# A change to a kernel

A Trainium2 kernel in raw Bass. Each change is traced through the code before it is run; then its result is given, and at the end why.

## The inputs

From the reference program:

~~~python
kernel_name = 'mk_adaln_d1_jaxref_r2_5b31fd'
~~~

The reference program's inputs, by name, type and shape:

~~~text
L0_attn_x: float32 [4, 2048, 512]
L0_attn_Wq: float32 [512, 512]
L0_attn_bq: float32 [512]
L0_attn_Wk: float32 [512, 512]
L0_attn_bk: float32 [512]
L0_attn_Wv: float32 [512, 512]
L0_attn_bv: float32 [512]
L0_attn_Wo: float32 [512, 512]
L0_attn_bo: float32 [512]
L0_ffn_w_gate: float32 [1408, 512]
L0_ffn_w_up: float32 [1408, 512]
L0_ffn_w_down: float32 [512, 1408]
L0_c: float32 [4, 512]
L0_wmod: float32 [512, 3072]
~~~

## The kernel

This version passes the check below. Parts that the changes do not touch are left out, as marked.

~~~python
from contextlib import ExitStack
import concourse.bass as bass
from concourse import mybir
ALU = mybir.AluOpType
ACT = mybir.ActivationFunctionType
AX = mybir.AxisListType
F32 = mybir.dt.float32
F16 = mybir.dt.float16
I32 = mybir.dt.int32
U32 = mybir.dt.uint32
P = 128
B, L, D = 4, 2048, 512
H, HD = 16, 32
BH = B * H
TOP = L // 5
NQ = TOP + TOP % 2
QT = -(-NQ // P)
# ... lines 18 to 31 left out
W_UP = 16.0
F_UP = 64.0
H_UP = 16.0
O_UP = 64.0
# ... lines 36 to 41 left out
def need(eng, sem, value):
    if isinstance(value, int) and value <= 0:
        return
    eng.wait_ge(sem, value)
# ... lines 46 to 52 left out
class Memory:
# ... lines 54 to 59 left out
    def sem(self, name):
        self.used.append(self.nc.alloc_semaphore(name))
        return self.used[-1]
    def sems(self, name, n):
        return [self.sem(f"{name}{k}") for k in range(n)]
    def clear_sems(self):
        self.nc.clear_and_free_semaphores(self.used)
def queries(nc, keep, io, scratch, con, proj, h_hi, h_lo):
# ... lines 68 to 72 left out
    with ExitStack() as stack:
# ... lines 74 to 94 left out
        c_loaded, wmod_loaded, bq_loaded = keep.sem("c_loaded"), keep.sems("wmod_loaded", 2), keep.sem("bq_loaded")
        proj_loaded, proj_hi, proj_lo = keep.sems("proj_loaded", 4), keep.sem("proj_hi"), keep.sem("proj_lo")
# ... lines 97 to 99 left out
        x_loaded = keep.sems("x_loaded", 3)
# ... lines 101 to 104 left out
        h_stored = keep.sems("h_stored", 2)
        q_ready, q_done, q_stored = keep.sem("q_ready"), keep.sem("q_done"), keep.sems("q_stored", 2)
# ... lines 107 to 112 left out
        with nc.Block() as block:
# ... lines 114 to 158 left out
            def _(pool):
# ... lines 160 to 165 left out
                def inverse_deviation(n):
# ... lines 167 to 172 left out
                    pool.tensor_tensor(shift[:, :], mv[:, :, 0], rstd[:, :], ALU.mult).then_inc(var_eps, 1)
                    pool.wait_ge(var_eps, n * 3 + 3)
                    pool.tensor_scalar(shift[:, :], shift[:, :], -1.0, None, ALU.mult).then_inc(rstd_done, 1)
# ... lines 176 to 189 left out
            def _(ve):
# ... lines 191 to 201 left out
                def low_of_weights(k):
                    ve.wait_ge(proj_hi, 2 * k + 2)
                    ve.scalar_tensor_tensor(out=proj[k][1][:, :, :], in0=wt[k % 2][:, :, :], scalar=W_UP,
                                            in1=proj[k][0][:, :, :], op0=ALU.mult, op1=ALU.subtract).then_inc(proj_lo, 1)
                def take_queries(n, t):
# ... lines 207 to 210 left out
                    ve.scalar_tensor_tensor(out=q32[n % 2][:, t, :], in0=mm[t][:, :], scalar=1.0 / W_UP, in1=bq[:, :],
                                            op0=ALU.mult, op1=ALU.add).then_inc(q_done, 1)
# ... lines 213 to 250 left out
            def _(act):
                def high_of_weights(k, half):
                    act.wait_ge(proj_loaded[k], 16)
                    part = slice(half * KC // 2, (half + 1) * KC // 2)
                    act.activation(proj[k][0][:, part, :], wt[k % 2][:, part, :], ACT.Copy, scale=W_UP).then_inc(proj_hi, 1)
                def center(n):
                    act.wait_ge(rstd_done, n + 1)
                    for t in range(TB):
                        last = act.activation(xt[n % 3][:, t, :], xt[n % 3][:, t, :], ACT.Identity, bias=shift[:, t:t + 1],
                                              scale=rstd[:, t:t + 1])
                    last.then_inc(xhat_done, 1)
                def modulate(n, chunks):
# ... lines 263 to 265 left out
                    for c in chunks:
                        act.wait_ge(h_turned, n * KC + c + 1)
                        act.activation(h32[:, c, :], tp[c % 2][:, :], ACT.Identity, bias=con["modT"][:, 0, c, b:b + 1],
                                       scale=con["modT"][:, 1, c, b:b + 1]).then_inc(h_done, 1)
                        if c % 2 == 1:
# ... lines 271 to 274 left out
                            act.activation(h_hi[n % 2][:, c - 1:c + 1, :], h32[:, c - 1:c + 1, :], ACT.Copy)\
# ... lines 276 to 280 left out
                def take_norms(n):
                    act.wait_ge(nrm_turned, n + 1)
                    need(act, nrm_stored, n * 16)
                    act.activation(nrmT[:, :], nps[0:H, :], ACT.Copy).then_inc(nrmT_done, 1)
# ... lines 285 to 402 left out
def keys_values(nc, keep, io, scratch, con, proj, h_hi, h_lo, early, ahead):
# ... lines 404 to 408 left out
    W = L // 2
# ... lines 410 to 429 left out
    LOAD_IN = {{3: 2, ONE_BANK: 11, ONE_BANK + 1: 14}.get(k, HALF_OF[k - 2] + 1): k for k in range(2, UNITS)}
# ... lines 431 to 434 left out
    with ExitStack() as stack:
# ... lines 436 to 441 left out
        spare = m.sb("t_spare", [P, 3 * W], F32)
# ... lines 443 to 449 left out
        f_src = [m.sb("f_src", [P, FF], F32), spare[:, 0:FF], m.sb("t_r", [P, W], F32)]
        f_amax, f_scale, f_inv = (m.sb(f"f_{k}", [P, FF // BLK], F32) for k in ("amax", "scale", "inv"))
# ... lines 452 to 454 left out
        f_hi, f_lo = ([m.sb(f"f_{k}", [P, FC, P], F16),
                       spare[:, FF + at:FF + at + FF // 2].bitcast(F16).rearrange("p (c n) -> p c n", n=P)]
                      for k, at in (("hi", 0), ("lo", FF // 2)))
        nrm, a, e = (spare[:, k * W:(k + 1) * W] for k in range(3))
# ... lines 459 to 487 left out
        h_in = keep.sems("h_in", 2)
# ... lines 489 to 491 left out
        wmod_in, mod2_ready, mod2_step, mod2_done, mod_stored = (
            keep.sems("wmod_in", 2), keep.sem("mod2_ready"), keep.sem("mod2_step"), keep.sem("mod2_done"), keep.sem("mod_stored"))
        f_loaded, f_step, f_read, f_done = keep.sems("f_loaded", 2), keep.sem("f_step"), keep.sem("f_read"), keep.sem("f_done")
        f_turned, fhi_done, flo_done, f_stored = (keep.sem("f_turned"), keep.sem("fhi_done"), keep.sem("flo_done"),
                                                  keep.sems("f_stored", 2))
# ... lines 497 to 501 left out
        summed, taken, list_moved, list_in, list_turned = (keep.sem("l_summed"), keep.sem("l_taken"), keep.sem("l_moved"),
# ... lines 503 to 534 left out
        def unit_at(s, g):
            return UNIT_IN.get((s * GROUPS + g) // KC)
        def last_unit(s, g):
            return UNIT_IN.get((s * GROUPS + g) // KC - 1)
        def turned_unit(s, g):
            return UNIT_IN.get((s * GROUPS + g) // KC - 2)
        with nc.Block() as block:
            @block.sync
            def _(sp):
                def load_unit(i):
                    t, loaded = source_of(i), f_loaded[i % 2]
# ... lines 546 to 549 left out
                    if is_down(i):
                        sp.dma_start(t[:, :], down_rows[i - GATE_UNITS]).then_inc(loaded, 16)
                    else:
                        sp.dma_start(t[:, 0:D], gate_rows[i]).then_inc(loaded, 16)
                        sp.dma_start(t[:, D:2 * D], up_rows[i]).then_inc(loaded, 16)
# ... lines 555 to 572 left out
                def next_unit(s, g):
                    i = LOAD_IN.get((s * GROUPS + g) // KC)
# ... lines 575 to 609 left out
                def load_key_rows(tiles, sems, h):
                    for k, part in enumerate((0, 1, 0)):
                        sp.dma_start(tiles[h][k * HD:(k + 1) * HD, :], scratch["k"][part, 0, h * HD:(h + 1) * HD, :]).then_inc(sems[h], 16)
                for s in range(BLOCKS):
# ... lines 614 to 632 left out
                    if s * GROUPS < max(SUM_AT) <= (s + 1) * GROUPS:
                        sp.wait_ge(taken, PARTS)
# ... lines 635 to 653 left out
            def _(pool):
# ... lines 655 to 658 left out
                def scale_unit(i):
                    n = columns(i)
                    pool.wait_ge(f_read, i + 1)
                    pool.tensor_tensor(blocks(f_quant[:, 0:n]), blocks(f_quant[:, 0:n]), per_block(f_scale[:, 0:n // BLK], n // BLK),
                                       ALU.mult).then_inc(f_done, 1)
# ... lines 664 to 680 left out
            def _(ve):
                def quantise(i, step):
# ... lines 683 to 685 left out
                    amax, scale, inv = f_amax[:, 0:nb], f_scale[:, 0:nb], f_inv[:, 0:nb]
# ... lines 687 to 692 left out
                    elif step == 1:
                        need(ve, f_done, i)
                        ve.tensor_scalar(scale, amax, 1.0 / 6.0, 1e-12, ALU.mult, ALU.max).then_inc(f_step, 1)
                    elif step == 2:
                        ve.reciprocal(inv, scale).then_inc(f_step, 1)
                    elif step == 3:
                        ve.scalar_tensor_tensor(out=blocks(src), in0=blocks(src), scalar=TIE_DOWN,
                                                in1=per_block(inv, nb), op0=ALU.mult, op1=ALU.mult).then_inc(f_step, 1)
                    elif step == 4:
                        ve.tensor_scalar(mg.bitcast(I32), src.bitcast(I32), EXP_BITS, None, ALU.bitwise_and).then_inc(f_step, 1)
                    elif step == 5:
                        ve.tensor_scalar(mg, mg, 1.0, ROUND, ALU.max, ALU.mult).then_inc(f_step, 1)
# ... lines 705 to 709 left out
                def low_of_unit(i):
                    n = columns(i)
                    ve.wait_ge(fhi_done, i + 1)
                    ve.scalar_tensor_tensor(out=f_rows[1][:, 0:n], in0=f_quant[:, 0:n], scalar=F_UP, in1=f_rows[0][:, 0:n],
                                            op0=ALU.mult, op1=ALU.subtract).then_inc(flo_done, 1)
                def take_mod(n):
# ... lines 716 to 723 left out
                    else:
# ... lines 725 to 728 left out
                        ve.scalar_tensor_tensor(out=mag[lanes, :], in0=raw[lanes, :], scalar=-1.0, in1=raw[lanes, :],
                                                op0=ALU.mult, op1=ALU.max).then_inc(mod2_step, 1)
                        ve.wait_ge(mod2_step, at + 3)
                        ve.tensor_scalar(mag[lanes, :], mag[lanes, :], 0.25, 2.0, ALU.max, ALU.mult).then_inc(mod2_step, 1)
                        ve.wait_ge(mod2_step, at + 4)
                        ve.tensor_tensor(out, sgn[lanes, :], mag[lanes, :], ALU.mult).then_inc(mod2_done, 1)
# ... lines 735 to 742 left out
                def keep_trial(k):
                    ve.wait_ge(summed_up, k + 1)
                    ve.tensor_scalar(enough[:, :], c_ps[:, 0:1], float(TOP), None, ALU.is_ge).then_inc(pick_step, 1)
                    ve.wait_ge(pick_step, k + 1)
                    ve.copy_predicated(best[:, :], enough[:, :], trial[:, :]).then_inc(settled, 1)
                def rank(g):
                    lim = best[:, :].bitcast(F32)
                    if g == 0:
# ... lines 751 to 755 left out
                        ve.tensor_tensor_scan(r[:, :], ones[:, :], e[:, :], 0.0, ALU.mult, ALU.add).then_inc(counted, 1)
                    elif g == 3:
                        ve.wait_ge(offset_ready, 1)
                        ve.tensor_scalar(left[:, :], c_ps[:, 1:2], -1.0, float(TOP), ALU.mult, ALU.add).then_inc(pick_step, 1)
# ... lines 760 to 762 left out
                        ve.scalar_tensor_tensor(out=e[:, :], in0=r[:, :], scalar=left[:, :], in1=e[:, :], op0=ALU.is_le,
                                                op1=ALU.mult).then_inc(pick_step, 1)
# ... lines 765 to 767 left out
                        ve.tensor_tensor_scan(r[:, :], ones[:, :], a[:, :], 0.0, ALU.mult, ALU.add).then_inc(counted, 1)
                    elif g == 6:
                        ve.wait_ge(offset_ready, 2)
                        ve.scalar_tensor_tensor(out=r[:, :], in0=r[:, :], scalar=c_ps[:, 3:4], in1=a[:, :], op0=ALU.add,
                                                op1=ALU.mult).then_inc(pick_step, 1)
# ... lines 773 to 791 left out
                def mark_high(p):
# ... lines 793 to 797 left out
                    ve.tensor_tensor(row_at[p % 2][:, :, :, :], row_at[p % 2][:, :, :, :],
                                     row[:, :, :].unsqueeze(2).to_broadcast([P, TILES, HIGH, QH]), ALU.mult).then_inc(marked, 1)
# ... lines 800 to 809 left out
                def rows_of_tokens():
                    ve.wait_ge(list_turned, 1)
                    turned = c_ps[:, 0:QT * BH].rearrange("p (t h) -> p t h", h=BH)
                    ve.scalar_tensor_tensor(out=con["chosen"][:, 0:QT - 1, :], in0=turned[:, 0:QT - 1, :], scalar=float(H),
                                            in1=base[:, :].unsqueeze(1).to_broadcast([P, QT - 1, BH]), op0=ALU.mult, op1=ALU.add).then_inc(early["listed"], 1)
                    ve.scalar_tensor_tensor(out=con["chosen"][0:LOW, QT - 1, :], in0=turned[0:LOW, QT - 1, :], scalar=float(H),
                                            in1=base[0:LOW, :], op0=ALU.mult, op1=ALU.add).then_inc(early["listed"], 1)
                def top_of_chunk(j):
# ... lines 818 to 820 left out
                    else:
                        ve.tensor_reduce(early["top_last"][:, :], c_ps[:, :], AX.X, ALU.max, negate=True).then_inc(warm_max, 1)
                        ve.wait_ge(warm_max, j + 1)
                        ve.tensor_scalar(early["by_group"][:, :], early["group"][:, :], early["top_last"][:, 0:1], None, ALU.mult)\
# ... lines 825 to 834 left out
                def first_head(w):
                    if w in (-6, -4):
                        u = (w + 6) // 2
                        ve.wait_ge(taken, PARTS)
# ... lines 839 to 846 left out
                ve.memset(v32[:, :, :, HD:VCOLS], 1.0 / O_UP).then_inc(ones_set, 1)
# ... lines 848 to 866 left out
                for s in range(BLOCKS):
                    for g in range(GROUPS):
# ... lines 869 to 872 left out
                        for unit, step in STEPS_AT.get(at, ()):
# ... lines 874 to 891 left out
            def _(act):
                def high_of_unit(i):
# ... lines 894 to 896 left out
                    act.activation(f_rows[0][:, 0:n], f_quant[:, 0:n], ACT.Copy, scale=F_UP).then_inc(fhi_done, 1)
                def take_sums(p):
                    act.wait_ge(summed, p + 1)
                    act.activation(blocks_of[:, p, :, :], g_ps[p % 2][0:HIGH * QH, 0:LOW * QH].rearrange("p (l h) -> p h l", h=QH),
                                   ACT.Copy).then_inc(taken, 1)
                def first_head(w):
                    if w in (0, 16):
                        u = w // 16
                        act.wait_ge(early["q_turned"], u + 1)
                        act.activation(early["q_max"][u][:, :], c_ps[0:KROWS, 0:NQ], ACT.Copy).then_inc(warm_taken, 1)
                    elif w == 15:
                        act.wait_ge(warm_rows, 1)
                        act.wait_ge(warm_copied, 1)
                        act.activation(early["q_exp"][0][KROWS:KROWS + 2, :], c_ps[0:2, 0:NQ], ACT.Copy).then_inc(warm_taken, 1)
                def take_values(s, t):
# ... lines 912 to 914 left out
                    act.activation(v32[:, :, t, 0:HD], heads_of(mm[t][:, :]), ACT.Copy, scale=1.0 / W_UP).then_inc(v_done, 1)
                act.wait_ge(bias_loaded, 32)
                for s in range(BLOCKS):
                    for g in range(GROUPS):
                        at = s * GROUPS + g
                        if g < KC:
# ... lines 921 to 923 left out
                            act.activation(k32[:, g, :], mm[g][:, :], ACT.Identity, bias=bk[:, g:g + 1],
                                           scale=1.0 / W_UP).then_inc(k_done, 1)
                        if g == KC:
                            act.wait_ge(k_done, s * KC + KC)
                            need(act, k_stored, s * 32)
                            act.activation(k_hi[:, :, :], k32[:, :, :], ACT.Copy).then_inc(khi_done, 1)
# ... lines 930 to 940 left out
            def _(pe):
# ... lines 942 to 988 left out
                def list_sums(p):
# ... lines 990 to 992 left out
                    need(pe, taken, p - 1)
# ... lines 994 to 1062 left out
def attend(nc, keep, scratch, con, ffn, early, ahead, shared, banks, then):
# ... lines 1064 to 1078 left out
    PROJECT_AT = {5: (-2, 0, False), 7: (-2, 1, True), 1: (-3, 2, True), 3: (-3, 3, False)}
    CHUNKS_AT = {0: ((1, 3), (1, 4)), 2: ((1, 5), (1, 6)), 4: ((2, 0),), 6: ((2, 1), (2, 2))}
    with ExitStack() as stack:
# ... lines 1082 to 1088 left out
        at_o = PB * PER * NQ
        o32 = shared[0:OROWS, at_o:at_o + QT * P]
        bo = early["bo"]
        o_odd = m.sb("o_odd", [P, QT, VCOLS], F32)
        o_both = m.sb("o_both", [P, QT, VCOLS], F32)
        o_inv = m.sb("o_inv", [P, QT], F32)
        o_div = m.sb("o_div", [P, QT, HD], F32)
        o_split = m.sb("o_split", [P, QT, KROWS], F16)
        oT = [m.sb(f"oT{u}", [KROWS, NQ], F16) for u in range(2)]
        wo_head = [m.sb(f"wo_head{u}", [KROWS, D], F16) for u in range(2)]
        token = m.sb("token", [P, QT, BH], U32)
        bv_head = [m.sb(f"bv_head{u}", [P, HD], F32) for u in range(2)]
        o_tile = [[part[:, 2 * t:2 * t + 2, :].rearrange("p c d -> p (c d)").bitcast(F32) for t in range(QT)]
                  for part in ffn["dn"]]
        ps_max, ps_exp, ps_out, ps_misc = banks[0:2], *banks[2:5]
# ... lines 1104 to 1110 stand in the diff
                                                   keep.sem("top_done"))
        rows_ready, rows_done = keep.sem("rows_ready"), keep.sem("rows_done")
        group_step, top_gathered = keep.sem("group_step"), keep.sem("top_gathered")
        s_ready, p_done, pv_done = keep.sem("s_ready"), keep.sem("p_done"), keep.sem("pv_done")
        qexp_done = keep.sem("qexp_done")
        o_done, o_turned, o_step, o_divided = (keep.sem("o_done"), keep.sem("o_turned"), keep.sem("o_step"),
                                               keep.sem("o_divided"))
        o_stored = keep.sems("o_stored", QT)
        o_zeroed = con["o_zeroed"]
        ahead.clear_sems()
        wo = then["wo"]
        o_rows = scratch["o"].rearrange("b l d -> (b l) d")
        o_blocks = scratch["o"].rearrange("b (j t p) d -> b j p t d", t=TB, p=P)
        v_d = scratch["v"].rearrange("b h p t r -> (b h) p t r")
        k_d = [scratch["k"][part].rearrange("b (h r) l -> (b h) r l", r=HD) for part in range(2)]
        def rows_of(t, total=NQ):
            return min(P, total - t * P)
# ... lines 1128 to 1137 left out
        def has(i, d):
            return not isinstance(i, int) or 0 <= i + d < BH
        with nc.Block() as block:
            @block.sync
            def _(sp):
                f_front, f_run = then["sync"](sp, o_divided, o_stored)
                def load_wo(h):
                    need(sp, o_proj, (h - 1) * QT)
# ... lines 1146 to 1165 left out
                def slot(i, u):
# ... lines 1167 to 1176 left out
                    if i == FRONT_IN:
                        for t in range(QT):
                            sp.wait_ge(o_stored[t], 16 * H)
                        f_front()
                    load_bv(i)
                    if i >= 1:
                        load_wo(i - 1)
                sp.wait_ge(token_set, 3)
                for i in range(BH):
                    slot(i, i % 2)
                load_wo(BH - 1)
                f_run()
            def in_turn(i, u, d):
                h = i + d
                if isinstance(i, int):
                    return (h // 2 + 1) * 16
                return (h + (2 - (u + d) % 2)) * 8
            @block.gpsimd
            def _(pool):
# ... lines 1196 to 1202 stand in the diff
                            if h % H == 0:
                                pool.wait_ge(o_zeroed, 16 * (L // N) * (h // H + 1))
                        pool.indirect_dma_start(o_rows, bass.IndirectOffsetOnAxis(ap=token[0:n, t, h:h + 1], axis=0),
                                                o_tile[h % 2][t][0:n, :], None, compute_op=ALU.add).then_inc(o_stored[t], 16)
                pool.wait_ge(token_set, 3)
                for h in range(BH):
                    if h >= 3:
                        cut_queries(pool, early, h)
                    if 1 <= h < BH - 2:
                        fetch_queries(pool, scratch, con, early, h + 2)
                    if h >= 6:
                        scatter(h - 6)
                f_constants, f_residual, f_modulate, f_scale_h, f_run = then["gpsimd"](pool)
                f_constants()
                scatter(BH - 6)
# ... lines 1218 to 1232 left out
            def _(ve):
                ve.memset(ps_out[:, :], 0.0).then_inc(o_pad, 1)
# ... lines 1235 to 1238 left out
                ve.tensor_scalar(early["bv"][:, :], early["bv"][:, :], O_UP, None, ALU.mult).then_inc(token_set, 1)
                f_hidden, f_moments, f_normalise, f_quantise, f_low_of_x, f_run = then["vector"](ve)
                def max_chunk(h, u, c):
                    t, half = c // 2, c % 2
                    ve.wait_ge(max_ready, h * CH + c + 1)
                    ps = ps_max[(u + c) % 2]
# ... lines 1245 to 1247 left out
                    else:
                        ve.tensor_reduce(top_last[:, :], ps[:, 0, :], AX.X, ALU.max, negate=True).then_inc(max_done, 1)
                        ve.wait_ge(max_done, h * CH + CH)
                        need(ve, top_gathered, h)
                        ve.tensor_scalar(by_group[:, :], group[:, :], top_last[:, 0:1], None, ALU.mult).then_inc(group_step, 1)
                def top_rows(h):
                    ve.tensor_reduce(top1[:, 0:QT - 1], top[:, :, :], AX.X, ALU.min).then_inc(top_step, 1)
                    ve.wait_ge(top_gathered, h + 1)
                    ve.tensor_reduce(top1[0:Q_LAST, QT - 1:QT], ps_misc[0:Q_LAST, 0:4], AX.X, ALU.min).then_inc(top_step, 1)
                    ve.wait_ge(top_step, h * 3 + 2)
                    need(ve, rows_ready, h)
                    ve.tensor_copy(top_parts[:, :, 0], top1[:, :]).then_inc(top_step, 1)
                    ve.wait_ge(top_step, h * 3 + 3)
                    ve.tensor_tensor(top_parts[:, :, 1], top1[:, :], top_parts[:, :, 0], ALU.subtract).then_inc(top_done, 1)
                def queries_again(h, u):
# ... lines 1263 to 1268 stand in the diff
                    ve.tensor_copy(oT[u][:, :], bank[0:KROWS, 0:NQ]).then_inc(o_back_taken, 1)
                def divide(h, u, bank, loaded):
                    ve.wait_ge(o_turned, h + 1)
                    turned = bank[:, 0:QT * OROWS].rearrange("p (t r) -> p t r", r=OROWS)
                    ve.tensor_copy(o_odd[:, :, :], turned[:, :, VTILE:OROWS]).then_inc(o_step, 1)
                    ve.wait_ge(o_step, h * 5 + 1)
                    ve.tensor_tensor(o_both[:, :, :], turned[:, :, 0:VCOLS], o_odd[:, :, :], ALU.add).then_inc(o_step, 1)
                    ve.wait_ge(o_step, h * 5 + 2)
                    ve.reciprocal(o_inv[:, :], o_both[:, :, HD]).then_inc(o_step, 1)
                    ve.wait_ge(o_step, h * 5 + 3)
                    need(ve, o_cut, h)
                    ve.tensor_tensor(o_div[:, :, :], o_both[:, :, 0:HD],
                                     o_inv[:, :].unsqueeze(2).to_broadcast([P, QT, HD]), ALU.mult).then_inc(o_divided, 1)
                    ve.wait_ge(o_divided, h + 1)
                    ve.wait_ge(bv_in[u], loaded)
# ... lines 1284 to 1294 left out
                    ve.sem_inc(top_step, 3)
                    ve.sem_inc(top_done, 1)
                    ve.sem_inc(qexp_done, 1)
                    for c in range(EARLY):
                        max_chunk(1, 1, c)
                def slot(i, u):
                    for k in range(STEPS):
                        if k == GATHER_AT and has(i, 1):
                            top_rows(i + 1)
                        for d, c in CHUNKS_AT.get(k, ()):
                            if has(i, d):
                                max_chunk(i + d, (u + d) % 2, c)
                        if k == TURN_AT and has(i, -1):
                            divide(i - 1, 1 - u, ps_misc, in_turn(i, u, -1))
                        if k == OUT_AT and has(i, 1):
# ... lines 1310 to 1315 stand in the diff
                        f_quantise(0)
                        f_moments(1, 1)
# ... lines 1318 to 1328 stand in the diff
            def _(act):
                scale = HD ** -0.5
                f_high_of_x, f_gate, f_run = then["scalar"](act)
                def take_queries(h, u):
                    act.wait_ge(q_turned, h + 1)
                    need(act, max_ready, h * CH - CH)
                    need(act, qexp_done, h - 1)
                    act.activation(q_max[u][:, :], ps_misc[0:KROWS, 0:NQ], ACT.Copy).then_inc(qsel_done, 1)
                def take_top(h, u):
                    act.wait_ge(rows_ready, h + 1)
                    need(act, s_ready, h * STEPS - STEPS)
                    act.activation(q_exp[u][KROWS:KROWS + 2, :], ps_misc[0:2, 0:NQ], ACT.Copy).then_inc(rows_done, 1)
                def exponentials(i, k):
                    act.wait_ge(s_ready, i * STEPS + k + 1)
                    need(act, pv_done, i * STEPS + k - PB + 1)
                    act.activation(p32[k % PB][:, :, :], ps_exp[:, :, 0:NQ], ACT.Exp, bias=con["p_bias"][:, 0:1],
                                   scale=scale).then_inc(p_done, 1)
                def take_output(h):
                    act.wait_ge(pv_done, h * STEPS + STEPS)
                    need(act, o_turned, h)
                    act.activation(o32[:, 0:NQ], ps_out[0:OROWS, 0:NQ], ACT.Copy).then_inc(o_done, 1)
                def take_rows(h, u, t, bank):
# ... lines 1351 to 1357 stand in the diff
                    act.wait_ge(o_pad, 2)
                def slot(i, u):
                    for k in range(STEPS):
                        exponentials(i, k)
                        if k == QUERIES_AT and has(i, 2):
                            take_queries(i + 2, u)
                        if k == OUT_AT and has(i, -1):
                            take_output(i - 1)
                        if k == ROWS_AT and has(i, 1):
# ... lines 1367 to 1386 stand in the diff
            def _(pe):
                f_turn_x, f_gate_up, f_run = then["tensor"](pe, o_taken)
                def turn_queries(h, u):
                    pe.wait_ge(q_cut, h + 1)
                    if isinstance(h, int) and h < 2:
                        need(pe, qsel_done, h)
# ... lines 1393 to 1399 stand in the diff
                                         start=True, stop=True)
                    last.then_inc(q_turned, 1)
                def scores_for_max(h, u, c, loaded):
                    t, half = c // 2, c % 2
                    if c == 0:
                        pe.wait_ge(km_in[u], loaded * 3)
# ... lines 1406 to 1412 stand in the diff
                            at = half * HALF + s * 512
                            last = pe.matmul(ps[:, s, :], q_max[u][:, t * P:(t + 1) * P], k_max[u][:, at:at + 512],
                                             start=True, stop=True)
                    else:
                        for j in range(4):
                            last = pe.matmul(ps[j * HD:j * HD + Q_LAST, 0, :], q_max[u][:, t * P:NQ],
                                             k_max[u][:, j * QUARTER:(j + 1) * QUARTER], start=True, stop=True)
                    last.then_inc(max_ready, 1)
                def gather_last(h):
                    pe.wait_ge(group_step, h + 1)
                    if isinstance(h, int):
                        pe.wait_ge(qsel_done, min(h + 2, BH))
                        if h == BH - 1:
                            pe.wait_ge(rows_done, h)
                    else:
# ... lines 1428 to 1430 left out
                    pe.matmul(ps_misc[0:HD, 0:4], same_row[:, :], by_group[:, :], start=True, stop=True).then_inc(top_gathered, 1)
                def rows(h):
# ... lines 1433 to 1435 left out
                    for t in range(QT):
                        n = rows_of(t)
                        last = pe.matmul(ps_misc[0:2, t * P:t * P + n], top_parts[0:n, t, :], con["ident16"][0:n, 0:n],
                                         start=True, stop=True)
                    last.then_inc(rows_ready, 1)
                def scores(i, u, k, loaded):
                    if k == 0:
                        pe.wait_ge(ke_in[u], loaded * 3)
# ... lines 1444 to 1450 left out
                def weigh(i, u, k, loaded):
                    if k == 0:
                        pe.wait_ge(v_in[u], loaded)
                        need(pe, o_done, i)
                    pe.wait_ge(p_done, i * STEPS + k + 1)
                    for s in range(PER):
                        t, at = k * PER + s, s * VTILE
                        last = pe.matmul(ps_out[at:at + VCOLS, 0:NQ], v_tok[u][:, t, :], p32[k % PB][:, s, :], start=k == 0,
                                         stop=k == STEPS - 1)
                    last.then_inc(pv_done, 1)
                def turn_output(h, bank):
                    pe.wait_ge(o_done, h + 1)
                    if isinstance(h, int) and h >= BH - 2:
                        if h == BH - 2:
                            pe.wait_ge(rows_done, BH)
                            pe.wait_ge(o_back_taken, BH - 2)
                    else:
                        pe.wait_ge(top_step, h * 3 + 8)
                    for t in range(QT):
# ... lines 1470 to 1489 stand in the diff
                    if has(i, d):
                        h = i + d
                        if k == 1 and has(i, 2):
                            pe.wait_ge(qsel_done, i + 3)
                        if k == 7 and has(i, 1):
# ... lines 1495 to 1502 stand in the diff
                    pe.sem_inc(rows_ready, 1)
                    for c in range(EARLY):
                        scores_for_max(1, 1, c, 16)
                    pe.wait_ge(o_pad, 2)
                def slot(i, u):
                    for k in range(STEPS):
                        scores(i, u, k, in_turn(i, u, 0))
                        if k == 1 and has(i, -1):
                            weigh(i - 1, 1 - u, STEPS - 2, None)
                            project_in_turn(i, u, k)
                            weigh(i - 1, 1 - u, STEPS - 1, None)
                        elif k > 1 and k % 2 == 1:
                            if k < STEPS - 1:
                                project_in_turn(i, u, k)
                            weigh(i, u, k - 3, in_turn(i, u, 0))
                            if k == STEPS - 1:
                                project_in_turn(i, u, k)
                            weigh(i, u, k - 2, in_turn(i, u, 0))
                        if k == GATHER_AT and has(i, 1):
                            gather_last(i + 1)
                        if k == ROWS_AT and has(i, 1):
                            rows(i + 1)
                        for n, (d, c) in enumerate(CHUNKS_AT.get(k, ())):
                            if has(i, d):
                                scores_for_max(i + d, (u + d) % 2, c, in_turn(i, u, d))
# ... lines 1528 to 1557 stand in the diff
    vec = {k: keep.sb(f"vec_{k}", [P, B, D], F32) for k in ("ga", "sb", "cb")}
    vec["gb"] = shared[:, 0:B * D].rearrange("p (b d) -> p b d", b=B)
    late = [shared[:, B * D + k * D:B * D + (k + 1) * D] for k in range(5)]
    half = keep.sb("f_half", [P, 1], F32)
    least = keep.sb("f_least", [P, FF // BLK], F32)
    xt = [keep.sb(f"f_x{u}", [P, D], F32) for u in range(2)]
    a_in = [keep.sb(f"a_in{u}", [P, D], F32) for u in range(2)]
    xn2, mg2 = (early["bridge"][0][:, k * FF:(k + 1) * FF] for k in range(2))
    xq2, hid = (early["bridge"][1][:, k * FF:(k + 1) * FF] for k in range(2))
    y, z = (t[:, 2 * FF:2 * FF + D] for t in early["bridge"])
    x2 = [keep.sb(f"x2_{k}", [P, D], F32) for k in range(2)] + late[3:5]
    stats = keep.sb("f_stats", [P, 6], F32)
    mv = keep.sb("f_mv", [P, 2], F32)
    rstd = keep.sb("f_rstd", [P, 1], F32)
    h = keep.sb("f_h", [P, D], F32)
    am1, sc1, in1 = (keep.sb(f"q1_{k}", [P, D // BLK], F32) for k in ("amax", "scale", "inv"))
# ... lines 1574 to 1577 left out
    am2, sc2, in2 = (keep.sb(f"q2_{k}", [P, FF // BLK], F32) for k in ("amax", "scale", "inv"))
# ... lines 1579 to 1586 left out
    fx_in, fa_in = keep.sems("fx_in", 2), keep.sems("fa_in", 2)
# ... lines 1588 to 1595 left out
    d_ready, z_done, res_done, out_done = keep.sem("d_ready"), keep.sem("z_done"), keep.sem("res_done"), keep.sems("out_done", 2)
# ... lines 1597 to 1623 left out
    def has(t, d):
        return not isinstance(t, int) or 0 <= t + d < NT
    def block_units(ve, t, n, src, am, sc, inv, xn, step, free, sign=1.0):
# ... lines 1627 to 1631 left out
        ve.scalar_tensor_tensor(out=sc[:, :], in0=am[:, :], scalar=1.0 / 6.0, in1=least[:, 0:nb], op0=ALU.mult,
# ... lines 1633 to 1636 left out
        ve.scalar_tensor_tensor(out=blocks(xn[:, :]), in0=blocks(src[:, :]), scalar=sign * TIE_DOWN,
                                in1=per_block(inv[:, :], nb), op0=ALU.mult, op1=ALU.mult).then_inc(step, 1)
    def add_magic(ve, t, xn, mg, step):
# ... lines 1640 to 1643 left out
        ve.tensor_scalar(mg[:, :], mg[:, :], 1.0, ROUND, ALU.max, ALU.mult).then_inc(step, 1)
# ... lines 1645 to 1696 left out
    def in_turn(t, t4):
        if isinstance(t, int):
            return (t // 2 + 1) * 16
        return (t + (2 - t4 % 2)) * 8
    def vector(ve):
# ... lines 1702 to 1710 left out
        def normalise(t, t4):
            ve.wait_ge(frs_done, t + 1)
            ve.tensor_scalar(h[:, :], x2[t4 % 4][:, :], mv[:, 0:1], rstd[:, 0:1], ALU.subtract, ALU.mult)\
# ... lines 1714 to 1734 left out
        def hidden(t, k):
            c0, n = F_COLS[k]
            ve.wait_ge(silu_done, t * NG + k + 1)
            ve.scalar_tensor_tensor(out=hid[:, c0:c0 + n], in0=ps_u[k % 2][:, 0:n], scalar=1.0 / F_UP,
                                    in1=s32[k % 2][:, 0:n], op0=ALU.mult, op1=ALU.mult).then_inc(hid_done, 1)
        def low_of_hidden(t, k):
            c0, n = T2_CHUNKS[k]
            ve.wait_ge(t_hi, turn2_at(t, k) + 1)
            ve.scalar_tensor_tensor(out=hT_lo[:, c0:c0 + n, :],
                                    in0=ps_t[(k + 1) % 2][:, 0:n * P].rearrange("p (c n) -> p c n", n=P),
                                    scalar=H_UP, in1=hT_hi[:, c0:c0 + n, :], op0=ALU.mult, op1=ALU.subtract)\
              .then_inc(t_lo, 1)
        def take_down(t, b):
            ve.wait_ge(d_ready, t + 1)
            need(ve, res_done, t)
            ve.scalar_tensor_tensor(out=z[:, :], in0=ps_d[:, :], scalar=1.0 / (F_UP * H_UP), in1=vec["gb"][:, b, :],
                                    op0=ALU.mult, op1=ALU.mult).then_inc(z_done, 1)
# ... lines 1752 to 1808 left out
    def gpsimd(pool):
# ... lines 1810 to 1815 left out
        def residual(t, t4, b):
            pool.wait_ge(fa_in[t4 % 2], in_turn(t, t4))
            if has(t, -1):
                hold(pool, x2_done, t, pool_held)
            pool.tensor_tensor(y[:, :], a_in[t4 % 2][:, :], vec["ga"][:, b, :], ALU.mult).then_inc(ga_done, 1)
            pool.wait_ge(ga_done, t + 1)
            pool.wait_ge(fx_in[t4 % 2], in_turn(t, t4))
            need(pool, res_done, t - 3)
            pool.tensor_tensor(x2[t4 % 4][:, :], xt[t4 % 2][:, :], y[:, :], ALU.add).then_inc(x2_done, 1)
        def modulate(t, b):
# ... lines 1826 to 1830 left out
            pool.tensor_tensor(h[:, :], h[:, :], vec["cb"][:, b, :], ALU.mult).then_inc(cb_done, 1)
            hold(pool, cb_done, t + 1, pool_held)
            pool.tensor_tensor(h[:, :], h[:, :], vec["sb"][:, b, :], ALU.add).then_inc(h2_done, 1)
        def scale_h(t):
            pool.wait_ge(q1_round, t + 1)
            need(pool, t_turned, turn1_at(t - 1) + 1 if has(t, -1) else 0)
            pool.tensor_tensor(blocks(xq1[:, :]), blocks(xn1[:, :]), per_block(sc1[:, :], D // BLK), ALU.mult)\
                .then_inc(q1_done, 1)
        def scale_hidden(t):
            pool.wait_ge(q2_round, t + 1)
            need(pool, t_turned, turn2_at(t - 1, 2) + 1 if has(t, -1) else 0)
            pool.tensor_tensor(blocks(xq2[:, :]), blocks(xn2[:, :]), per_block(sc2[:, :], FF // BLK), ALU.mult)\
                .then_inc(q2_done, 1)
        def result(t, t4):
            pool.wait_ge(z_done, t + 1)
            need(pool, out_done[t4 % 2], in_turn(t, t4) - 16)
# ... lines 1847 to 1871 left out
    def scalar(act):
        def high_of_x(t):
            act.wait_ge(t_turned, turn1_at(t) + 1)
            need(act, g_ready, t * NG)
            act.activation(xT_hi[:, :, :], ps_t[0][:, :].rearrange("p (c n) -> p c n", n=P), ACT.Copy).then_inc(t_hi, 1)
        def gate(t, k):
# ... lines 1878 to 1880 left out
            act.activation(s32[k % 2][:, 0:n], ps_g[k % 2][:, 0:n], ACT.Silu, scale=1.0 / F_UP).then_inc(silu_done, 1)
        def high_of_hidden(t, k):
# ... lines 1883 to 1885 left out
            act.activation(hT_hi[:, c0:c0 + n, :], ps_t[(k + 1) % 2][:, 0:n * P].rearrange("p (c n) -> p c n", n=P),
                           ACT.Copy, scale=H_UP).then_inc(t_hi, 1)
        def magic(t):
            act.wait_ge(q2_step, t * QS + 5)
            act.activation(mg2[:, :], mg2[:, :], ACT.Copy, scale=ROUND).then_inc(q2_step, 1)
# ... lines 1891 to 1914 left out
    def tensor(pe, projected):
# ... lines 1916 to 1949 left out
                    turn_x(turn)
                pe.wait_ge(t_lo, turn2_at(t, k) + 1)
                for c in range(c0, c0 + n):
                    w_hi, w_lo = ffn["dn"][0], ffn["dn"][1]
                    pe.matmul(ps_d[:, :], hT_hi[:, c, :], w_hi[:, c, :], start=c == 0, stop=False)
                    pe.matmul(ps_d[:, :], hT_hi[:, c, :], w_lo[:, c, :], start=False, stop=False)
                    last = pe.matmul(ps_d[:, :], hT_lo[:, c, :], w_hi[:, c, :], start=False, stop=c == FC - 1)
            last.then_inc(d_ready, 1)
        def slot(t, t4, b1, b2, b_z):
            if at(t, 0):
                return
            if at(t, 1) or at(t, 2):
                turn_x(t)
            if at(t, 1):
                for k in range(NG):
# ... lines 1965 to 1971 stand in the diff
                turn_hidden(t - 2, 1)
            gate_up(t, 0)
            if has(t, -2):
                turn_hidden(t - 2, 2)
            gate_up(t, 1)
            gate_up(t, 2)
            if has(t, -2):
                down(t - 2, t + 1 if has(t, 1) else None)
        def last():
            for t in (NT - 2, NT - 1):
                for k in range(len(T2_CHUNKS)):
                    turn_hidden(t, k)
                down(t)
        def run():
            drive(pe, slot, last)
        return turn_x, gate_up, run
    return {"wo": proj[3], "sync": sync, "vector": vector, "gpsimd": gpsimd, "scalar": scalar, "tensor": tensor}
def build(nc, io):
    with ExitStack() as top:
        keep = Memory(nc, top)
# ... lines 1992 to 2017 left out
        early_q = {
# ... lines 2019 to 2031 left out
            "q_in": keep.sems("q_in", 2),
            "km_in": keep.sems("km_in", 2),
            "ke_in": keep.sems("ke_in", 2),
            "v_in": keep.sems("v_in", 2),
# ... lines 2036 to 2049 left out
        banks = [keep.ps(f"pair{k}", [P, 2, 512]) for k in range(3)] + [keep.ps(f"bank{k}", [P, 512]) for k in range(2)]
# ... lines 2051 to 2076 left out
~~~

## The check

Each version is built for the chip and then run in the instruction-level simulator with its race detector on. The run must end, and the outputs must be finite and agree with the reference within bounds. A version can fail by a data race, a semaphore race, a deadlock, NaN or inf, wrong values, a read of memory that it has not written, or a refusal by the build. The simulator fills memory that was never written with NaN and refuses most reads of bytes that still belong to an earlier tile.

## Change 1, to the kernel above

~~~diff
--- before.py
+++ after.py
@@ -1104,7 +1104,7 @@
         o_pad, token_set = keep.sem("o_pad"), keep.sem("token_set")
         wo_in, bv_in = keep.sems("wo_in", 2), keep.sems("bv_in", 2)
         o_cut, o_back, o_back_taken = keep.sem("o_cut"), keep.sem("o_back"), keep.sem("o_back_taken")
-        o_proj, o_taken = keep.sem("o_proj"), keep.sem("o_taken")
+        o_proj, o_taken = keep.sem("o_proj"), keep.sems("o_taken", 2)
         km_in, ke_in, v_in = (early[k] for k in ("km_in", "ke_in", "v_in"))
         qsel_done = keep.sem("qsel_done")
         max_ready, max_done, top_step, top_done = (keep.sem("max_ready"), keep.sem("max_done"), keep.sem("top_step"),
@@ -1196,7 +1196,7 @@
                 def scatter(h):
                     for t in range(QT):
                         n = rows_of(t, TOP)
-                        pool.wait_ge(o_taken, h * QT + t + 1)
+                        pool.wait_ge(o_taken[t % 2], h * 2 + t // 2 + 1)
                         if t == 0:
                             for k in range(QT):
                                 need(pool, o_stored[k], 16 * h)
@@ -1263,6 +1263,11 @@
                     ve.wait_ge(qsel_done, h + 1)
                     need(ve, s_ready, h * STEPS - STEPS)
                     ve.tensor_copy(q_exp[u][0:KROWS, :], q_max[u][:, :]).then_inc(qexp_done, 1)
+                def take_rows(h, u, t, bank):
+                    n = rows_of(t, TOP)
+                    ve.wait_ge(o_proj, h * QT + t + 1)
+                    need(ve, o_stored[t], h * 16 - 16)
+                    ve.tensor_scalar(o_tile[u][t][0:n, :], bank[0:n, :], 1.0 / (W_UP * O_UP), None, ALU.mult).then_inc(o_taken[1], 1)
                 def take_back(h, u, bank):
                     ve.wait_ge(o_back, h + 1)
                     need(ve, o_proj, h * QT - QT)
@@ -1310,6 +1315,10 @@
                             queries_again(i + 1, 1 - u)
                         if k == BACK_AT and has(i, -2):
                             take_back(i - 2, u, ps_misc)
+                        if k in PROJECT_AT:
+                            d, t, misc = PROJECT_AT[k]
+                            if t % 2 and has(i, d):
+                                take_rows(i + d, (u + d) % 2, t, ps_misc if misc else ps_max[1 - u][:, 1, :])
                     if isinstance(i, int) and i == BH - 2:
                         f_moments(0, 0)
                         f_normalise(0, 0)
@@ -1318,11 +1327,16 @@
                 def last():
                     f_low_of_x(0)
                     f_normalise(1, 1)
+                    take_rows(BH - 3, 1, 3, ps_misc)
                     take_back(BH - 2, 0, ps_misc)
                     divide(BH - 1, 1, ps_out, in_turn(BH - 1, 1, 0))
                     f_quantise(1)
                     f_hidden(0, 0)
+                    for t in (1, 3):
+                        take_rows(BH - 2, 0, t, ps_misc)
                     take_back(BH - 1, 1, ps_out)
+                    for t in (1, 3):
+                        take_rows(BH - 1, 1, t, ps_misc)
                     f_run()
                 drive(ve, first, slot, last)
             @block.scalar
@@ -1351,7 +1365,7 @@
                     n = rows_of(t, TOP)
                     act.wait_ge(o_proj, h * QT + t + 1)
                     need(act, o_stored[t], h * 16 - 16)
-                    act.activation(o_tile[u][t][0:n, :], bank[0:n, :], ACT.Copy, scale=1.0 / (W_UP * O_UP)).then_inc(o_taken, 1)
+                    act.activation(o_tile[u][t][0:n, :], bank[0:n, :], ACT.Copy, scale=1.0 / (W_UP * O_UP)).then_inc(o_taken[0], 1)
                 def first():
                     act.sem_inc(qsel_done, 2)
                     act.sem_inc(rows_done, 1)
@@ -1367,20 +1381,19 @@
                             take_top(i + 1, 1 - u)
                         if k in PROJECT_AT:
                             d, t, misc = PROJECT_AT[k]
-                            if has(i, d):
+                            if t % 2 == 0 and has(i, d):
                                 take_rows(i + d, (u + d) % 2, t, ps_misc if misc else ps_max[1 - u][:, 1, :])
                 def last():
                     take_rows(BH - 3, 1, 2, ps_max[0][:, 0, :])
                     f_high_of_x(0)
                     take_output(BH - 1)
-                    take_rows(BH - 3, 1, 3, ps_misc)
                     f_gate(0, 0)
-                    for t in range(QT):
-                        take_rows(BH - 2, 0, t, ps_misc if t % 2 else ps_max[0][:, 0, :])
+                    for t in (0, 2):
+                        take_rows(BH - 2, 0, t, ps_max[0][:, 0, :])
                     f_gate(0, 1)
                     f_gate(0, 2)
-                    for t in range(QT):
-                        take_rows(BH - 1, 1, t, ps_misc if t % 2 else ps_max[0][:, 0, :])
+                    for t in (0, 2):
+                        take_rows(BH - 1, 1, t, ps_max[0][:, 0, :])
                     f_run()
                 drive(act, first, slot, last)
             @block.tensor
@@ -1393,7 +1406,7 @@
                     else:
                         pe.wait_ge(rows_done, h - 1)
                     if not isinstance(h, int) or h >= 5:
-                        pe.wait_ge(o_taken, (h - 5) * QT + 2)
+                        pe.wait_ge(o_taken[1], (h - 5) * 2 + 1)
                     for t in range(QT):
                         n = rows_of(t)
                         last = pe.matmul(ps_misc[0:KROWS, t * P:t * P + n], q_split[u][0:n, t, :], con["ident16"][0:n, 0:n],
@@ -1406,7 +1419,7 @@
                         pe.wait_ge(qsel_done, h + 1)
                     need(pe, max_done, h * CH + c - 1)
                     if c == 1 and (not isinstance(h, int) or h >= 4):
-                        pe.wait_ge(o_taken, (h - 4) * QT + 1)
+                        pe.wait_ge(o_taken[0], (h - 4) * 2 + 1)
                     ps = ps_max[(u + c) % 2]
                     if c < FULL:
                         for s in range(2):
@@ -1470,20 +1483,20 @@
                         last = pe.transpose(bank[:, t * OROWS:(t + 1) * OROWS], o32[:, t * P:(t + 1) * P],
                                             con["ident"][0:OROWS, 0:OROWS])
                     last.then_inc(o_turned, 1)
-                def turn_back(h, bank, taken):
+                def turn_back(h, bank, by, taken):
                     pe.wait_ge(o_cut, h + 1)
-                    need(pe, o_taken, taken)
+                    need(pe, o_taken[by], taken)
                     for t in range(QT):
                         n = rows_of(t)
                         last = pe.matmul(bank[0:KROWS, t * P:t * P + n], o_split[0:n, t, :], con["ident16"][0:n, 0:n],
                                          start=True, stop=True)
                     last.then_inc(o_back, 1)
-                def project(h, u, t, bank, loaded, taken):
+                def project(h, u, t, bank, loaded, by, taken):
                     n = rows_of(t, TOP)
                     if t == 0:
                         pe.wait_ge(wo_in[u], loaded * 3)
                         pe.wait_ge(o_back_taken, h + 1)
-                    need(pe, o_taken, taken)
+                    need(pe, o_taken[by], taken)
                     pe.matmul(bank[0:n, :], oT[u][:, t * P:t * P + n], wo_head[u][:, :], start=True, stop=True).then_inc(o_proj, 1)
                 def project_in_turn(i, u, k):
                     d, t, misc = PROJECT_AT[k]
@@ -1495,8 +1508,8 @@
                             pe.wait_ge(rows_done, i + 2)
                         if k == 7 and not has(i, 1):
                             pe.wait_ge(o_divided, i)
-                        taken = {0: h * QT, 1: 0, 2: 0, 3: 0}[t]
-                        project(h, (u + d) % 2, t, ps_misc if misc else ps_max[1 - u][:, 1, :], in_turn(i, u, d), taken)
+                        taken = {0: h * 2, 2: h * 2 + 1}.get(t, 0)
+                        project(h, (u + d) % 2, t, ps_misc if misc else ps_max[1 - u][:, 1, :], in_turn(i, u, d), 1, taken)
                 def first():
                     pe.sem_inc(max_ready, CH)
                     pe.sem_inc(top_gathered, 1)
@@ -1528,30 +1541,29 @@
                             if k == QUERIES_AT and n == 0 and has(i, 2):
                                 turn_queries(i + 2, u)
                         if k == BACK_AT and has(i, -2):
-                            turn_back(i - 2, ps_misc, (i - 3) * QT + 3)
+                            turn_back(i - 2, ps_misc, 0, (i - 3) * 2 + 2)
                         if k == TURN_AT and has(i, -1):
                             turn_output(i - 1, ps_misc)
                 def last():
                     spare = ps_max[0][:, 0, :]
-                    def project_last(h, t, taken):
-                        project(h, h % 2, t, ps_misc if t % 2 else spare, in_turn(h, h % 2, 0), taken)
+                    def project_last(h, t):
+                        project(h, h % 2, t, ps_misc if t % 2 else spare, in_turn(h, h % 2, 0), t % 2, h * 2 + t // 2)
                     weigh(BH - 1, 1, STEPS - 2, None)
-                    project_last(BH - 3, 2, (BH - 3) * QT + 1)
+                    project_last(BH - 3, 2)
                     f_turn_x(0)
                     weigh(BH - 1, 1, STEPS - 1, None)
-                    project_last(BH - 3, 3, (BH - 3) * QT + 2)
+                    project_last(BH - 3, 3)
                     pe.wait_ge(con["f_in"], 4 * 16)
                     f_gate_up(0, 0)
-                    turn_back(BH - 2, ps_misc, (BH - 2) * QT)
+                    turn_back(BH - 2, ps_misc, 1, (BH - 2) * 2)
                     turn_output(BH - 1, ps_out)
                     f_gate_up(0, 1)
-                    project_last(BH - 2, 0, (BH - 2) * QT - 1)
-                    for t in range(1, QT):
-                        project_last(BH - 2, t, (BH - 2) * QT + t - 1)
-                    turn_back(BH - 1, ps_out, 0)
+                    for t in range(QT):
+                        project_last(BH - 2, t)
+                    turn_back(BH - 1, ps_out, 0, 0)
                     f_gate_up(0, 2)
                     for t in range(QT):
-                        project_last(BH - 1, t, (BH - 1) * QT + t - 1)
+                        project_last(BH - 1, t)
                     f_run()
                 drive(pe, first, slot, last)
 def feed_forward(nc, keep, io, scratch, con, proj, ffn, early, shared, banks):
@@ -1965,7 +1977,8 @@
                     gate_up(1, k)
                 return
             if at(t, 2):
-                pe.wait_ge(projected, BH * QT)
+                for by in range(2):
+                    pe.wait_ge(projected[by], BH * 2)
             if has(t, -2):
                 turn_hidden(t - 2, 0)
             if has(t, -2):
~~~

### Trace

1. Hunks in order.
- `o_taken` becomes two semaphores.
- Pool `scatter` waits on `o_taken[t % 2]` for `h * 2 + t // 2 + 1`.
- VectorE gains `take_rows`: reads a PSUM bank, writes `o_tile[u][t]`, increments `o_taken[1]`.
- The VectorE slot calls it for odd t after `take_back`; its `last` gains five calls.
- ScalarE `take_rows` increments `o_taken[0]` and handles even t only, in slots and `last`.
- `turn_queries` and `scores_for_max` waits are rescaled.
- `turn_back` and `project` gain `by`; the slot table becomes `{0: h * 2, 2: h * 2 + 1}`.
- PE `last` uses `project_last(h, t)`.
- The feed-forward `projected` wait covers both semaphores.

2. Sizes: TOP = 409, NQ = 410, QT = 4, BH = 64. Each head gives two increments to each semaphore: t = 0, 2 on [0], t = 1, 3 on [1]. `scatter(0)` waits [0]≥1, [1]≥1, [0]≥2, [1]≥2. For h = 63, t = 3 it waits [1]≥128. All match the producer order.

3. Operand legality. `ve.tensor_scalar(o_tile..., bank..., 1.0 / (W_UP * O_UP), None, ALU.mult)` reads one fp32 PSUM tensor and writes fp32 SBUF. The Trainium skill page on PSUM allows VectorE to read any dtype there. Scaling by 1/256 matches ScalarE's Copy with scale, and the rows `0:n` are the same.

4. `o_tile` reuse. Does VectorE overwrite a tile still being scattered? `need(ve, o_stored[t], h * 16 - 16)` requires scatters through h-2, and parity u repeats every two heads. For h = 2 it waits 16, which is scatter(0) complete. The pool waits for `16 * h` on all four before the next head's scatter, so one head's increments cannot stand in for another's. Closed.

5. Bank `ps_max[1-u][:, 1, :]` in slot i. At k=0, chunk (1,4) fills pair 1-u. Chunk 6 at k=2 is the short one, uses half 0, and waits `max_done >= h*7+5`, so chunk 4 has been read. At k=3, t=3 of head i-3 goes to half 1. At k=5, t=0 of head i-2 goes to the same half and waits [1]≥2(i-2), exactly t=3 of head i-3 read by VectorE. At k=6, chunk (2,1) waits [0]≥2(i-2)+1, exactly t=0 of head i-2. i=2 gives 0 then 1; i=30 gives 56 then 57. Closed.

6. Bank `ps_misc` in slot i. Head i-3's t=1 was written in slot i-1 at k=7. `turn_queries(i+2)` waits [1]≥2(i-3)+1, that very read. At k=1, t=2 follows.

7. In slots 62 and 63 there is no `turn_queries`, so does t=2 at k=1 overwrite an unread t=1? The old table waited for nothing, and ScalarE queue order was a possible protection that moving t=1 would remove. The new entry `2: h * 2 + 1` with by=1 waits for t=1 of the same head: 119 for head 59. This removed ordering is replaced.

8. Later in the slot, `turn_back(i-2)` waits [0]≥2(i-3)+2, t=2 of head i-3 read by ScalarE. At i=2 the value is 0 and `need` skips it. At k=7, t=1 waits `rows_done` i+2, or `o_divided` i when no next head exists, so earlier readers have finished.

9. PE `last`. project(61,2) in `spare` waits [0]≥123, t=0 of 61. project(61,3) in `ps_misc` waits [1]≥123, t=1 of 61. `turn_back(62)` waits [1]≥124, t=3 of 61. project(62,·) waits [0]≥124, [1]≥124, [0]≥125, [1]≥125; t=0 also waits for `o_back_taken` 63, which releases `ps_misc`. project(63,·) waits 126, 126, 127, 127. `turn_back(63)` writes `ps_out`, released by `o_cut` 64. Then `projected` waits 128 on both, the exact totals.

10. Can the added VectorE waits lock a slot? At k=3 project t=3 waits on no VectorE work placed later. At k=7, project waits for rows from `top_rows(i+1)`, placed earlier on VectorE. The take is before `f_moments` or `f_quantise` at the end of the slot, so PE's next k=1 wait is served. No cycle.

11. VectorE `last` against PE: take(61,3) precedes `take_back(62)`, and PE's project(61,3) precedes `turn_back(62)`. take(62,1) follows `f_hidden(0, 0)`, which waits for ScalarE `f_gate(0, 0)`; that gate precedes ScalarE's takes of 62. PE projects (62,1) without needing `f_hidden`; (62,3) needs take(62,1). take(62,3) precedes `take_back(63)`, and PE issues `turn_back(63)` after project(62,3). No cycle among these three engines.

12. Pool side: `scatter(62)` now needs takes placed after VectorE's `f_quantise(1)`, which needs the pool's `f_modulate` of tile 1. If the pool scatters 62 before modulating tile 1, a loop would form. The pool's order after `scatter(BH - 6)` is left out, so this cannot be decided. One constraint is visible: PE `f_turn_x(0)` comes before project(61,3), so the pool's scale of tile 0 already had to precede `scatter(61)`. The printed lines give no cycle.

13. Races between readers: [0] has only ScalarE increments, [1] only VectorE ones. Each bank has one reader per projection. Thus ScalarE and VectorE do not read the same projected bank at once, which the skill's PSUM page calls a collision. One semaphore is added; the total cannot be formed.

14. The riskiest new access is VectorE's t=1 read of `ps_misc` against PE's t=2 projection in slots 62 and 63, closed by `2: h * 2 + 1`. The residual risk is a deadlock through the unprinted pool tail. The forecast is a pass.

Verdict before the run: it passes the check (chance of passing: 77 in 100).

### Result

The version passed the check. It also gave the right result on a Trainium2 chip.

## Why change 1 passed

A near version failed with a data race:

~~~text
PsumBankConflict: PSUM bank conflict (core 0): PE WRITE(bank1) and the earlier DVE READ(bank1) both use PSUM bank 7, partitions 0-31, and nothing orders them: the earlier instruction is DVE instruction #2203 and engine PE is only synchronized with DVE instructions through #2202.
Prior Instruction I-10900 : DVE TensorScalarPtr wait:S[o_stored1]>=928 out=[dt.float32@dn1_set+512:[[2816, 128], [1, 512]]] in=[dt.float32@bank1_set:[[512, 128], [1, 512]], 0.0009765625] op0=AluOpType.mult reverse0=False op1=AluOpType.bypass reverse1=False apply_transpose=False is_tensor_scalar_addr=False is_scalar_tensor_tensor=False is_tensor_tensor_scan=False negate_second_output=False  update:S[o_taken1]++1
[cut]
~~~

From that version to this one:

~~~diff
--- before.py
+++ after.py
@@ -1509,5 +1509,5 @@
                         if k == 7 and not has(i, 1):
                             pe.wait_ge(o_divided, i)
-                        taken = h * 2 if t == 0 else 0
+                        taken = {0: h * 2, 2: h * 2 + 1}.get(t, 0)
                         project(h, (u + d) % 2, t, ps_misc if misc else ps_max[1 - u][:, 1, :], in_turn(i, u, d), 1, taken)
                 def first():
~~~

The tightest place is `ps_misc` after t=1 of a head moves to VectorE. PE writes t=1 at k=7 of slot i-1 and t=2 of the same head at k=1 of slot i. Up to slot 61, `turn_queries(i + 2)` can only proceed past `pe.wait_ge(o_taken[1], (h - 5) * 2 + 1)`, which is that t=1 read. In slot 62, `has(i, 2)` is false, so this wait is gone. The entry `2: h * 2 + 1` replaces it: for head 59, `o_taken[1]` must reach 119.

The near version had `h * 2 if t == 0 else 0`, so t=2 waited for nothing. Its message names a DVE read of `bank1` with `S[o_stored1]>=928`. Since 59 * 16 - 16 = 928, that is t=1 of head 59. The PE write is not named, but the repair adds a wait before the projection of t=2 alone, and for head 59 that projection is in slot 62.

The old table also had 0 for t=2. There ScalarE took every t, and its queue is strict FIFO by a skill page, so a PE wait on a later exponential likely covered the read; the waits in `scores` are left out. The deciding rule comes from the message: nothing orders PE's write with the DVE read. A skill page calls such an overlap on one bank and quadrant a collision.

The trace in hindsight. Step 7 decided it: it found the lost `turn_queries` wait in slots 62 and 63, and computed 119 for head 59, the very head that the near version's message gives. One step is false. Step 3 says the scaling "by 1/256 matches"; `W_UP * O_UP` is 16 * 64 = 1024, and the message prints 0.0009765625. Both engines use the same expression, so the finding stands. Step 12 rested on the left-out pool order and left a deadlock open; the pass settles that no such hang occurs in this version. Step 10 leaned on slot constants that are not printed. The counts in steps 2, 5, 8 and 9 hold on recount.

To carry over. When some readers of a PSUM bank move to another engine, check the bank's next write in the last loop trips too, where a conditional call that carried the wait no longer runs; here only t=2's own wait covers slots 62 and 63.
